# A change to a kernel

A Trainium2 kernel in raw Bass. Each change is traced through the code before it is run; then its result is given, and at the end why.

## The inputs

From the reference program:

~~~python
kernel_name = 'mk_decoder_preln_d2_seqx_r8_6d664f'
~~~

The reference program's inputs, by name, type and shape:

~~~text
x: float32 [2, 512, 128]
ctx_768: float32 [2, 77, 96]
L0_attn_cons_vec: float32 [16]
L0_attn_Wq: float32 [128, 128]
L0_attn_bq: float32 [128]
L0_attn_Wk: float32 [128, 128]
L0_attn_bk: float32 [128]
L0_attn_Wv: float32 [128, 128]
L0_attn_bv: float32 [128]
L0_attn_cg_W: float32 [128, 16]
L0_attn_cg_b: float32 [16]
L0_attn_am_W: float32 [16, 16]
L0_attn_am_b: float32 [16]
L0_attn_ca_Win: float32 [128, 384]
L0_attn_ca_bin: float32 [384]
L0_attn_ca_Wout: float32 [128, 128]
L0_attn_ca_bout: float32 [128]
L0_attn_mc_Win: float32 [128, 384]
L0_attn_mc_bin: float32 [384]
L0_attn_mc_Wout: float32 [128, 128]
L0_attn_mc_bout: float32 [128]
L0_attn_Wo: float32 [128, 128]
L0_attn_bo: float32 [128]
L0_xattn_Wq: float32 [128, 128]
L0_xattn_bq: float32 [128]
L0_xattn_Wk: float32 [96, 128]
L0_xattn_bk: float32 [128]
L0_xattn_Wv: float32 [96, 128]
L0_xattn_bv: float32 [128]
L0_xattn_Wo: float32 [128, 128]
L0_xattn_bo: float32 [128]
L0_ffn_centroids: float32 [8, 128]
L0_ffn_routing_bias: float32 [8]
L0_ffn_Wfc_r: float32 [8, 512, 128]
L0_ffn_Wproj_r: float32 [8, 128, 512]
L0_ffn_Wfc_sh: float32 [2, 512, 128]
L0_ffn_Wproj_sh: float32 [2, 128, 512]
L1_attn_qkv_w: float32 [384, 128]
L1_attn_qkv_b: float32 [384]
L1_attn_proj_w: float32 [128, 128]
L1_attn_proj_b: float32 [128]
L1_xattn_Wq: float32 [128, 128]
L1_xattn_bq: float32 [128]
L1_xattn_Wk: float32 [96, 128]
L1_xattn_bk: float32 [128]
L1_xattn_Wv: float32 [96, 128]
L1_xattn_bv: float32 [128]
L1_xattn_W1: float32 [128, 256]
L1_xattn_b1: float32 [256]
L1_xattn_W2: float32 [256, 128]
L1_xattn_b2: float32 [128]
L1_ffn_Wg: float32 [16, 128]
L1_ffn_W1: float32 [16, 128, 128]
L1_ffn_W2: float32 [16, 64, 128]
L1_ffn_Ws1: float32 [128, 256]
L1_ffn_Ws2: float32 [128, 128]
~~~

## The kernel

This version passes the check below. Parts that the changes do not touch are left out, as marked.

~~~python
from contextlib import ExitStack
import numpy as np
import concourse.bass as bass
from concourse import mybir
F32 = mybir.dt.float32
BF16 = mybir.dt.bfloat16
F32R = mybir.dt.float32r
ALU = mybir.AluOpType
ACT = mybir.ActivationFunctionType
AX = mybir.AxisListType
P = 128
D = 128
NB, S = 2, 512
NT = NB * S // P
TPB = S // P
# ... lines 16 to 43 left out
    def __init__(self, K, tag, banks=(0, 1)):
        self.K, self.tag, self.banks = K, tag, banks
# ... lines 46 to 54 left out
        K, nc = self.K, self.K.nc
        nc.scalar.activation(K.warm[:, :], K.eps[:, :], ACT.Sqrt)
    def stats(self, dve, b):
        K, nc = self.K, self.K.nc
# ... lines 59 to 64 left out
        K, nc = self.K, self.K.nc
# ... lines 66 to 73 left out
        K, nc = self.K, self.K.nc
# ... lines 75 to 81 left out
        K, nc = self.K, self.K.nc
# ... lines 83 to 87 left out
        K, nc = self.K, self.K.nc
# ... lines 89 to 95 left out
        K, nc = self.K, self.K.nc
# ... lines 97 to 110 left out
    def __init__(self, q, k, v, rows, heads, hd, b, key_tiles, q0, k0, out, scale, width, mparts, after=()):
# ... lines 112 to 114 left out
        self.after = after
# ... lines 116 to 176 left out
class Attention:
# ... lines 178 to 183 left out
    def __init__(self, K, tag, jobs, lead, lead_blocks, probs, osb, negmax, prologue=(), extras=None, held=(), evacuate_on_vector=False,
                 busy=(0, 0, 7)):
        self.evacuate_on_vector = evacuate_on_vector
        self.K, self.jobs, self.lead, self.lead_blocks = K, jobs, lead, lead_blocks
# ... lines 188 to 300 left out
        before = self.free_at[step][0]
# ... lines 302 to 313 left out
    def tensor(self, pe):
        K, nc, ps = self.K, self.K.nc, self.K.ps
        for step in self.order:
            kind, u, i = step
            if kind == "K":
                keep_busy(K, i, u)
# ... lines 320 to 384 left out
        nc, ps = self.K.nc, self.K.ps
# ... lines 386 to 436 left out
        nc, ps = self.K.nc, self.K.ps
# ... lines 438 to 485 left out
        self.K, self.items, self.slots, self.bank = K, items, slots, bank
# ... lines 487 to 527 left out
        K, nc, it = self.K, self.K.nc, self.items[n]
        bank = self.bank(n)
# ... lines 530 to 538 left out
        K, nc, it = self.K, self.K.nc, self.items[n]
# ... lines 540 to 566 left out
        K, nc, it = self.K, self.K.nc, self.items[n]
        bank = self.bank(n)
# ... lines 569 to 666 left out
def keep_busy(K, bank, count):
    for _ in range(count):
        K.nc.tensor.matmul(K.ps[:, bank, 3 * P:4 * P], K.squares[:, 0, :], K.squares[:, 1, :], start=True, stop=True,
                           skip_group_check=True)
def turn_tiles(nc, pe, K, src, bank0, ready, sem, first=0, count=NT):
# ... lines 672 to 689 left out
        K = Kernel()
        K.nc = nc
        K.sem = Sems(nc, ctx)
        def sb(name, shape, dt=F32, where=ctx):
            return where.enter_context(nc.sbuf_tensor(name, shape, dt))
        K.ps = ctx.enter_context(nc.psum_tensor("ps", [P, 8, 512], F32))
        K.x_tok = sb("x_tok", [P, NT, D])
        K.h_ft = sb("h_ft", [P, NB * S])
        K.xn = sb("xn", [P, NT, D])
        K.stats = sb("stats", [P, NT, 6])
        K.mv = sb("mv", [P, NT, 2])
        K.std = sb("std", [P, 2, NT])
        K.eps = sb("eps", [P, 1])
        K.warm = sb("warm", [P, 1])
        K.ident = sb("ident", [P, P])
        K.inv = sb("inv", [P, 64])
        K.by_strip = sb("columns_by_strip", [P, len(COLUMNS)])
        K.gate = sb("gate", [P, HALF])
# ... lines 708 to 716 left out
        K.squares = squares_sb
# ... lines 718 to 801 left out
        K, nc, ps, bank = self.K, self.K.nc, self.K.ps, self.bank_of.get(step)
# ... lines 803 to 848 left out
        K, nc = self.K, self.K.nc
# ... lines 850 to 1061 left out
            summed(nc.vector.tensor_tensor(gate_bias[:, :], gate_bias[:, :], col_at["L0_attn_cg_b"], ALU.add))
            dve.wait_ge(ln.turned, NT)
            nc.vector.tensor_copy(K.h_ft[:, HALF:2 * HALF], K.ps[:, ln.banks[1], :]).then_inc(ln.h_by_dve, 1)
            dve.wait_ge(made_v, 5)
            att.weight_chain = Chain(dve, K.sem("weights_quantised"))
            att.vector(dve)
def attention_block(nc, att):
    with nc.Block() as block:
        @block.sync
        def _(sp):
            att.sync(sp)
        @block.scalar
        def _(act):
            att.scalar(act)
        @block.tensor
        def _(pe):
            att.tensor(pe)
        @block.vector
        def _(dve):
            att.vector(dve)
def add_product(nc, dve, K, bank0, bias_row, done, added):
    for b in range(NB):
        tiles = K.x_tok[:, b * TPB:(b + 1) * TPB, :]
        nc.vector.tensor_tensor(tiles, tiles, bias_row.unsqueeze(1).broadcast_to([P, TPB, D]),
                                ALU.add).then_inc(added, 1)
    for b in range(NB):
        dve.wait_ge(added, NB + b)
        dve.wait_ge(done, TPB * (b + 1))
        tiles = K.x_tok[:, b * TPB:(b + 1) * TPB, :]
        nc.vector.tensor_tensor(tiles, tiles, K.ps[:, bank0 + b, :].rearrange("p (t d) -> p t d", d=D),
                                ALU.add).then_inc(added, 1)
def cross_attention_wide(K, sb, st, W, col, row, A, y_ft, tok_a, ft_a, late, ffn0_loaded, rest_loaded):
    nc = K.nc
    wfc, wproj, w1, w2, ws1, ws2, xw1, xw2 = late
    NK = CTX_LEN
    qx = sb("qx", [P, NB * S], F32, st)
    kx = sb("kx", [P, NB * NK], F32, st)
    vx = sb("vx", [NK, NB, D], F32, st)
    sx = sb("sx", [P, NT, NK], F32, st)
    px = sb("px", [NK, NB * S], F32, st)
    st8 = sb("st8", [P, 3, NT], F32, st)
    ln = LayerNorm(K, "ln1")
    n = {k: K.sem("x0_" + k) for k in ("kv_done", "k_out", "v_out", "q_done", "q_out", "s_done", "max_done",
                                       "shifted", "exp_done", "sum_done", "inverted", "normed", "turned", "p_out",
                                       "o_done", "o_out", "y_done", "added")}
    scale = 16.0 ** -0.5
    with nc.Block() as block:
        @block.sync
        def _(sp):
            sp.dma_start(wfc[:, :, :], A["L0_ffn_Wfc"]).then_inc(ffn0_loaded, 16)
            sp.dma_start(wproj[:, :, :], A["L0_ffn_Wproj"]).then_inc(ffn0_loaded, 16)
            sp.dma_start(w1[:, :, :], A["L1_ffn_W1"]).then_inc(rest_loaded, 16)
            sp.dma_start(w2[:, :, :], A["L1_ffn_W2"]).then_inc(rest_loaded, 16)
            sp.dma_start(ws1[:, :], A["L1_ffn_Ws1"]).then_inc(rest_loaded, 16)
            sp.dma_start(ws2[:, :], A["L1_ffn_Ws2"]).then_inc(rest_loaded, 16)
            sp.dma_start(xw1[:, :], A["L1_xattn_W1"]).then_inc(rest_loaded, 16)
            sp.dma_start(xw2[:, :, :], A["L1_xattn_W2"]).then_inc(rest_loaded, 16)
        @block.tensor
        def _(pe):
            nc.tensor.matmul(K.ps[:, 7, 0:NB * NK], W["L0_xattn_Wk"][:, :], y_ft[:, :], start=True,
                             stop=True).then_inc(n["kv_done"], 1)
            for b in range(NB):
# ... lines 1124 to 1134 stand in the diff
                    pe.wait_ge(n["q_out"], i // TPB + 1)
# ... lines 1136 to 1152 stand in the diff
                                 skip_group_check=True).then_inc(n["y_done"], 1)
        @block.scalar
        def _(act):
            act.wait_ge(n["kv_done"], 1)
            nc.scalar.activation(kx[:, :], K.ps[:, 7, 0:NB * NK], ACT.Identity,
                                 bias=col["L0_xattn_bk"]).then_inc(n["k_out"], 1)
            ln.scalar(act)
            for b in range(NB):
                act.wait_ge(n["q_done"], b + 1)
                nc.scalar.activation(qx[:, b * S:(b + 1) * S], K.ps[:, 2 + b, :], ACT.Identity,
                                     bias=col["L0_xattn_bq"]).then_inc(n["q_out"], 1)
            for b in range(NB):
                act.wait_ge(n["shifted"], b + 1)
                tiles = sx[:, b * TPB:(b + 1) * TPB, :]
                nc.scalar.activation(tiles, tiles, ACT.Exp, scale=scale).then_inc(n["exp_done"], 1)
            for b in range(NB):
                act.wait_ge(n["turned"], TPB * (b + 1))
                nc.scalar.copy(px[:, b * S:(b + 1) * S], K.ps[0:NK, b, :]).then_inc(n["p_out"], 1)
            for b in range(NB):
                act.wait_ge(n["o_done"], b + 1)
                nc.scalar.copy(ft_a[:, b * S:(b + 1) * S], K.ps[:, 2 + b, :]).then_inc(n["o_out"], 1)
        @block.vector
        def _(dve):
            ln.vector(dve)
            dve.wait_ge(n["kv_done"], 3)
            nc.vector.tensor_tensor(vx[:, :, :], K.ps[0:NK, 6, 0:NB * D].rearrange("p (b d) -> p b d", b=NB),
                                    row["L0_xattn_bv"][0:NK, :].unsqueeze(1).broadcast_to([NK, NB, D]),
                                    ALU.add).then_inc(n["v_out"], 1)
            for b in range(NB):
                t = slice(b * TPB, (b + 1) * TPB)
                scores = K.ps[:, 4 + b, 0:TPB * NK].rearrange("p (t k) -> p t k", k=NK)
                dve.wait_ge(n["s_done"], TPB * (b + 1))
                nc.vector.tensor_reduce(st8[:, 0, t], scores, AX.X, ALU.max).then_inc(n["max_done"], 1)
                dve.wait_ge(n["max_done"], b + 1)
                nc.vector.tensor_tensor(sx[:, t, :], scores, st8[:, 0, t].unsqueeze(2).broadcast_to([P, TPB, NK]),
                                        ALU.subtract).then_inc(n["shifted"], 1)
            for b in range(NB):
                t = slice(b * TPB, (b + 1) * TPB)
                dve.wait_ge(n["exp_done"], b + 1)
                nc.vector.tensor_reduce(st8[:, 1, t], sx[:, t, :], AX.X, ALU.add).then_inc(n["sum_done"], 1)
                dve.wait_ge(n["sum_done"], b + 1)
                nc.vector.reciprocal(st8[:, 2, t], st8[:, 1, t]).then_inc(n["inverted"], 1)
                dve.wait_ge(n["inverted"], b + 1)
                nc.vector.tensor_tensor(sx[:, t, :], sx[:, t, :],
                                        st8[:, 2, t].unsqueeze(2).broadcast_to([P, TPB, NK]),
                                        ALU.mult).then_inc(n["normed"], 1)
            add_product(nc, dve, K, 4, row["L0_xattn_bo"], n["y_done"], n["added"])
def top2(nc, dve, K, sb, st, tag, E, keys):
    chain = Chain(dve, K.sem(tag + "_top2"))
    down = sb(tag + "_down", [P, NT, E], F32, st)
    hit = sb(tag + "_hit", [P, NT, E], F32, st)
    best = sb(tag + "_best", [P, NT], F32, st)
    hot = [sb(f"{tag}_hot{i}", [P, NT, E], F32, st) for i in range(2)]
    for e in range(E):
        chain(nc.vector.memset(down[:, :, e:e + 1], float(E - e)))
    def run():
        wide = best[:, :].unsqueeze(2).broadcast_to([P, NT, E])
        for i in range(2):
            chain(nc.vector.tensor_reduce(best[:, :], keys, AX.X, ALU.max))
            chain(nc.vector.tensor_tensor(hit[:, :, :], keys, wide, ALU.is_equal))
            chain(nc.vector.tensor_tensor(hit[:, :, :], hit[:, :, :], down[:, :, :], ALU.mult))
            chain(nc.vector.tensor_reduce(best[:, :], hit[:, :, :], AX.X, ALU.max))
# ... lines 1215 to 1270 left out
        self.K, self.W, self.row, self.y_ft = K, W, row, y_ft
# ... lines 1272 to 1290 left out
        K, nc, keys = self.K, self.K.nc, NB * CTX_LEN
# ... lines 1292 to 1298 left out
        K, nc = self.K, self.K.nc
# ... lines 1300 to 1305 left out
        pool.wait_ge(self.n["first"], 1)
        self.K.nc.gpsimd.tensor_tensor(self.parts[:, LOW, :], self.full[:, :], as_f32(self.parts[:, HIGH, :]),
                                       ALU.subtract).then_inc(self.n["second"], 1)
    def values(self, dve, bank):
        K, nc = self.K, self.K.nc
        dve.wait_ge(self.n["made"], self.MADE)
        dve.wait_ge(self.n["first"], 1)
        bias = self.row["L1_xattn_bv"][0:CTX_LEN, :].rearrange("p (h d) -> p h d", d=8)
        for b in range(NB):
            product = K.ps[0:CTX_LEN, bank, 256 + b * D:256 + (b + 1) * D]
            nc.vector.tensor_tensor(self.v[0:CTX_LEN, b, 0, :, 0:8], product.rearrange("p (h d) -> p h d", d=8), bias,
                                    ALU.add).then_inc(self.n["v_out"], 1)
    def load(self, sp):
        n, loads = self.n, 0
        sp.wait_ge(n["made"], 5)
        for c, (_, part) in enumerate(PASSES):
            sp.wait_ge(n[("first", "second")[part]], 1)
            for j in range(4):
                for b in range(NB):
                    sp.dma_start(as_f32(self.k[32 * j + c:32 * j + 32:4, :, j, b * CTX_PAD:b * CTX_PAD + CTX_LEN]),
                                 as_f32(self.parts[32 * j:32 * j + 32, part, b * CTX_LEN:(b + 1) * CTX_LEN])) \
                        .then_inc(n["stacked"], 16)
                    loads += 1
        sp.wait_ge(n["stacked"], 16 * loads)
def experts_gelu(K, sb, st, W, routing_b, wfc, wproj, ffn0_loaded, nc, Q, X, weights, columns_sb):
    E, NS, FT = 8, 2, 4
    ln = LayerNorm(K, "ln2")
    SLOTS, LAG, WS = 6, 3, 3
    hid = sb("hid", [P, SLOTS, 512], F32, st)
    h2 = sb("h2", [P, 2, NB * S], F32R, st)
    wfc2 = sb("wfc2", [P, WS, 2, 512], F32R, st)
    comb = sb("comb", [P, NT, E], F32, st)
    raw = sb("raw", [P, NT, E], F32, st)
    rs = sb("rs", [P, NT, E], F32, st)
    keys = sb("keys", [P, NT, E], F32, st)
    tmp = sb("tmp", [P, NT, E], F32, st)
    g2 = sb("g2", [P, 6, NT], F32, st)
    n = {k: K.sem("f0_" + k) for k in ("raw_done", "biased", "sig1", "sig2", "gathered", "e_done", "comb_ready",
                                       "h_high", "h_low", "w_high", "w_low", "fc_done", "gelu_done", "hid_used",
                                       "residual", "y_read", "constants", "bias_turned", "bias_out", "wT_turned",
                                       "wT_out", "ends")}
    next_ln = LayerNorm(K, "ln3", banks=(6, 7))
    bias0 = COLUMNS.index("L1_attn_bq")
    order = list(range(E, E + NS)) + list(range(E))
    work = [(e, b) for e in order[:-2] for b in range(NB)] + [(e, b) for b in range(NB) for e in order[-2:]]
    final = {b: max(g for g, w in enumerate(work) if w[1] == b) for b in range(NB)}
    before = {g: max([p for p in range(g) if work[p][1] == b], default=None) for g, (_, b) in enumerate(work)}
    M = FT * len(work)
    PER = FT * NB
    ROUTING_AT = 2 * FT
    BIAS_AT = 4 * FT
    CROSS_AT = 6 * FT
    def y_bank(g):
        return g % 2
    def cut_high(act, k):
        if k >= WS:
            act.wait_ge(n["fc_done"], PER * (k - WS + 1))
        nc.scalar.copy(wfc2[:, k % WS, HIGH, :], wfc[:, order[k], :]).then_inc(n["w_high"], 1)
    def cut_low(eng, ops, k):
        eng.wait_ge(n["w_high"], k + 1)
        ops.tensor_tensor(wfc2[:, k % WS, LOW, :], wfc[:, order[k], :], as_f32(wfc2[:, k % WS, HIGH, :]),
                          ALU.subtract).then_inc(n["w_low"], 1)
# ... lines 1368 to 1379 stand in the diff
                if m < NB * FT and m % FT == 0:
                    pe.wait_ge(n["h_low"], b + 1)
                if m >= 4:
                    pe.wait_ge(n["gelu_done"], m - 3)
                if m % FT == 0:
                    pe.wait_ge(n["w_low"], k + 1)
                f = (m % FT) * P
                three_passes(nc, K.ps[:, 2 + m % 4, :], lambda a: wfc2[:, k % WS, a, f:f + P],
                             lambda a: h2[:, a, b * S:(b + 1) * S], True, True).then_inc(n["fc_done"], 1)
            def proj(m):
                g, f = m // FT, m % FT
                e = work[g][0]
                pe.wait_ge(n["gelu_done"], m + 1)
                if f == 0 and g >= 2:
                    pe.wait_ge(n["y_read"], g - 1)
                for i in range(TPB):
                    last = nc.tensor.matmul(K.ps[:, y_bank(g), i * P:(i + 1) * P], hid[:, m % SLOTS, i * P:(i + 1) * P],
                                            wproj[:, FT * e + f, :], start=(f == 0 and i == 0), stop=(f == FT - 1),
                                            skip_group_check=True)
                last.then_inc(n["hid_used"], 1)
            for m in range(M + LAG):
                if m < M:
                    fc(m)
                if m == BIAS_AT:
                    for a in range(3):
                        nc.tensor.transpose(K.ps[0:1, 6, a * P:(a + 1) * P], columns_sb[:, bias0 + a:bias0 + a + 1],
                                            K.ident[:, :]).then_inc(n["bias_turned"], 1)
                if m == BIAS_AT + 4:
                    pe.wait_ge(n["bias_out"], 3)
                    for a in range(WeightQuant.COUNT):
                        nc.tensor.transpose(K.ps[:, 6, a * P:(a + 1) * P], weights.out[:, a, :], K.ident[:, :]) \
                            .then_inc(n["wT_turned"], 1)
                if m == CROSS_AT:
                    pe.wait_ge(n["comb_ready"], 1)
                    X.project(pe, 7)
                if m == M:
                    pe.wait_ge(n["wT_out"], 3)
                    next_ln.turn(pe, 0)
                if m >= LAG:
                    proj(m - LAG)
            pe.wait_ge(X.n["first"], 1)
            pe.wait_ge(X.n["v_out"], NB)
            pe.wait_ge(n["gelu_done"], M)
            pe.wait_ge(n["constants"], 11)
            Q.bias_first(K)
            next_ln.turn(pe, 1)
        @block.scalar
        def _(act):
            def strip_order(tile, source):
                return (tile.rearrange("p (j g d) -> p j g d", j=4, g=4),
                        source.rearrange("p (d g j) -> p j g d", g=4, j=4))
            act.wait_ge(ffn0_loaded, 32)
            cut_high(act, 0)
            ln.scalar(act)
            ln.wait(act)
            for b in range(NB):
                nc.scalar.copy(h2[:, HIGH, b * S:(b + 1) * S], K.h_ft[:, b * S:(b + 1) * S]).then_inc(n["h_high"], 1)
            cut_high(act, 1)
            act.wait_ge(n["biased"], 1)
            nc.scalar.activation(rs[:, :, :], raw[:, :, :], ACT.Sigmoid).then_inc(n["sig1"], 1)
            nc.scalar.activation(keys[:, :, :], tmp[:, :, :], ACT.Sigmoid).then_inc(n["sig2"], 1)
            for m in range(M):
# ... lines 1442 to 1600 left out
        self.K = K
# ... lines 1602 to 1614 left out
        self.K, self.bank, self.n, self.tops, self.ones = K, bank, 2 * w, tops, ones
# ... lines 1616 to 1620 left out
        K, nc, n = self.K, self.K.nc, self.n
        pe.wait_ge(self.reduced, 1)
        nc.tensor.transpose(K.ps[0:n, self.bank, 0:P], ends, K.ident[:, :]).then_inc(self.turned, 1)
        pe.wait_ge(self.diagonal, 1)
        nc.tensor.matmul(K.ps[:, self.bank, P:P + n], self.ones[0:n, :], self.tops[0:n, 1:1 + n], start=True,
                         stop=True, skip_group_check=True).then_inc(self.spread, 1)
    def vector(self, dve, chain):
        K, nc, n = self.K, self.K.nc, self.n
        dve.wait_ge(self.turned, 1)
        chain(nc.vector.tensor_reduce(self.tops[0:n, 0:1], K.ps[0:n, self.bank, 0:P], AX.X, ALU.max))
        nc.vector.tensor_scalar(self.tops[0:n, 1:1 + n], K.ident[0:n, 0:n], self.tops[0:n, 0:1], None, ALU.mult) \
            .then_inc(self.diagonal, 1)
        dve.wait_ge(self.spread, 1)
        return K.ps[:, self.bank, P:P + n]
def quantised_attention(K, sb, st, row, Q, tok_a, ft_a, nc):
    T = NB * S
    q = sb("q_strips", [P, 4, T], BF16, st)
    k = sb("k_strips", [P, 4, T], BF16, st)
    t = sb("qkv_scaled", [P, 3, T], F32, st)
    ints = sb("ints", [P, 2, T], BF16, st)
    x_scaled = sb("x_scaled", [P, T], F32, st)
    xq = sb("xq", [P, T], F32R, st)
    w_high = sb("wq_high", [P, 2, D], F32R, st)
    w_low = sb("wq_low", [P, 2, D], F32R, st)
    w_v = sb("wq_v", [P, D], F32, st)
    o_ints = sb("o_ints", [P, NT, D], BF16, st)
    x_range = Ranges(nc, sb("x_range", [P, 6, 1], F32, st), 1)
    qkv_range = Ranges(nc, sb("qkv_range", [P, 6, 3], F32, st), 3)
    out_range = Ranges(nc, sb("out_range", [P, 6, 1], F32, st), 1)
    tops = sb("tops", [6, 7], F32, st)
    score_scale = sb("score_scale", [P, 1], F32, st)
    mparts = sb("mparts_q", [4, 3, 2, 512], BF16, st)
    n = {x: K.sem("q1_" + x) for x in ("x_scale", "x_quant", "w_high", "w_low", "w_v", "q_done", "k_done", "v_done",
                                       "reduced", "ranges", "q_scaled", "k_scaled", "v_scaled", "k_first", "q_ints0", "k_ints0", "q_ints1", "k_ints1",
                                       "v_ints", "v_ready", "first_strip", "strips", "score_scale", "o_scaled",
                                       "o_ints", "o_turned", "o_out0", "o_out1", "bias_added", "y_done", "added")}
    spread_qkv = Spread(K, "q1_qkv", 0, 3, tops, Q.ones)
    spread_out = Spread(K, "q1_out", 0, 1, tops, Q.ones)
    BANK = Q.BANK
    def half(b):
        return slice(b * S, (b + 1) * S)
    jobs = []
    for b in range(NB):
        for g in range(4):
            for first, count in [(0, 2), (2, 2)] if g == b == 0 else [(0, 4)]:
                jobs.append(StripJob(q, k, Q.v, g, b, tok_a, score_scale, mparts, first, count))
    jobs[0].after = [(n["first_strip"], 2), (n["q_scaled"], 2), (n["v_scaled"], 2)]
    for u in range(2, len(jobs)):
        jobs[u].after = [(n["strips"], 2 * (u - 1))]
    jobs[0].after_b = [(n["k_first"], 1), (n["k_scaled"], 1), (n["v_scaled"], 2)]
    for b in range(NB):
        jobs[5 * b].after_v = [(n["v_ready"], b + 1)]
    att = QuantAttention(K, "attq", jobs, 2, 8, *attention_buffers(sb, "q", st), evacuate_on_vector=True,
                         busy=(12, 2, 1))
    def strip_of(ops, which, g, b):
        return ops.tensor_scalar((q, k)[which][:, g, half(b)], ints[:, which, half(b)], Q.low(which, g),
                                 Q.high(which, g), ALU.max, ALU.min)
    with nc.Block() as block:
        @block.tensor
        def _(pe):
            for b in range(NB):
# ... lines 1682 to 1687 stand in the diff
                    pe.wait_ge(n["x_quant"], b + 1)
                    nc.tensor.matmul(K.ps[:, BANK[a] + b, :], w_high[:, a, :], xq[:, half(b)], start=False, stop=False,
                                     skip_group_check=True)
                    pe.wait_ge(n["w_low"], 1)
                    nc.tensor.matmul(K.ps[:, BANK[a] + b, :], w_low[:, a, :], xq[:, half(b)], start=False, stop=True,
                                     skip_group_check=True).then_inc((n["q_done"], n["k_done"])[a], 1)
            pe.wait_ge(n["w_v"], 1)
            for b in range(NB):
                for i in range(TPB):
                    tokens = slice(b * S + i * P, b * S + (i + 1) * P)
                    last = nc.tensor.matmul(K.ps[:, BANK[2] + b, i * P:(i + 1) * P], as_f32(xq[:, tokens]), w_v[:, :],
                                            start=False, stop=True, skip_group_check=True)
                last.then_inc(n["v_done"], 1)
# ... lines 1701 to 1706 stand in the diff
                                 Q.ident[:, :], start=True, stop=True, skip_group_check=True) \
# ... lines 1708 to 1713 stand in the diff
        @block.scalar
        def _(act):
            act.wait_ge(n["x_scale"], 1)
            scale = x_range.column(Ranges.SCALE)
            nc.scalar.activation(w_high[:, :, :], Q.wT[:, 0:2, :], ACT.Identity, scale=scale).then_inc(n["w_high"], 1)
            nc.scalar.activation(w_v[:, :], Q.wT[:, 2, :], ACT.Identity, scale=scale).then_inc(n["w_v"], 1)
            act.wait_ge(n["ranges"], 1)
            for a, b in ((0, 0), (0, 1), (1, 1), (2, 0), (2, 1)):
                nc.scalar.activation(t[:, a, half(b)], K.ps[:, BANK[a] + b, :], ACT.Identity, bias=Q.round[:, :],
                                     scale=qkv_range.column(Ranges.INV, a)) \
                    .then_inc((n["q_scaled"], n["k_scaled"], n["v_scaled"])[a], 1)
            nc.scalar.activation(K.warm[:, :], K.eps[:, :], ACT.Exp)
            act.wait_ge(n["score_scale"], 1)
            att.scalar(act)
            act.wait_ge(n["o_turned"], TPB)
            nc.scalar.copy(ft_a[:, half(0)], K.ps[:, 4, :]).then_inc(n["o_out0"], 1)
        @block.vector
        def _(dve):
            chain = Chain(dve, K.sem("q1_chain"))
            ends = x_range.tile[:, 0:2, 0]
            chain(nc.vector.scalar_tensor_tensor(out=ends, in0=Q.ends[:, :, 0], scalar=0.0, in1=Q.ends[:, :, 1],
                                                 op0=ALU.max, op1=ALU.max))
            chain(x_range.follow_ints(chain))
            nc.vector.engine_nop().then_inc(n["x_scale"], 1)
            chain(x_range.scaled(nc.vector, x_scaled[:, half(0)], K.h_ft[:, half(0)]))
            x_range.ints(nc.vector, xq[:, half(0)], x_scaled[:, half(0)]).then_inc(n["x_quant"], 1)
            dve.wait_ge(n["w_high"], 1)
            nc.vector.scalar_tensor_tensor(out=w_low[:, :, :], in0=Q.wT[:, 0:2, :], scalar=x_range.column(Ranges.SCALE),
                                           in1=as_f32(w_high[:, :, :]), op0=ALU.mult, op1=ALU.subtract) \
                .then_inc(n["w_low"], 1)
            chain(x_range.scaled(nc.vector, x_scaled[:, half(1)], K.h_ft[:, half(1)]))
            x_range.ints(nc.vector, xq[:, half(1)], x_scaled[:, half(1)]).then_inc(n["x_quant"], 1)
            for a in range(3):
                dve.wait_ge((n["q_done"], n["k_done"], n["v_done"])[a], 2)
                last = qkv_range.reduce(chain, K.ps[:, BANK[a]:BANK[a] + 2, :].rearrange("p b t -> p (b t)"), a)
                if a < 2:
                    chain(last)
            last.then_inc(spread_qkv.reduced, 1)
            ends = spread_qkv.vector(dve, chain).rearrange("p (e a) -> p e a", e=2)
            chain(nc.vector.tensor_scalar(qkv_range.tile[:, 0:2, :], ends, 0.0, None, ALU.max))
            qkv_range.follow_ints(chain).then_inc(n["ranges"], 1)
            dve.wait_ge(n["ranges"], 1)
            qkv_range.scaled(nc.vector, t[:, 1, half(0)], K.ps[:, BANK[1], :], 1).then_inc(n["k_first"], 1)
            dve.wait_ge(n["k_first"], 1)
            qkv_range.ints(nc.vector, ints[:, 1, half(0)], t[:, 1, half(0)], 1).then_inc(n["k_ints0"], 1)
            dve.wait_ge(n["q_scaled"], 1)
            qkv_range.ints(nc.vector, ints[:, 0, half(0)], t[:, 0, half(0)], 0).then_inc(n["q_ints0"], 1)
            dve.wait_ge(n["k_ints0"], 1)
            strip_of(nc.vector, 1, 0, 0).then_inc(n["first_strip"], 1)
            dve.wait_ge(n["q_ints0"], 1)
            strip_of(nc.vector, 0, 0, 0).then_inc(n["first_strip"], 1)
            nc.vector.tensor_scalar(score_scale[:, :], qkv_range.column(Ranges.SCALE, 0),
                                    qkv_range.column(Ranges.SCALE, 1), 8.0 ** -0.5, ALU.mult, ALU.mult) \
                .then_inc(n["score_scale"], 1)
            att.vector(dve)
            dve.wait_ge(*att.free_at["T", len(jobs) - 1, 0][1])
            flat = tok_a[:, :, :].rearrange("p t d -> p (t d)")
            out_range.reduce(chain, flat).then_inc(spread_out.reduced, 1)
            for b in range(NB):
                tiles = K.x_tok[:, b * TPB:(b + 1) * TPB, :]
                nc.vector.tensor_tensor(tiles, tiles, row["L1_attn_proj_b"].unsqueeze(1).broadcast_to([P, TPB, D]),
# ... lines 1775 to 1793 left out
                                               op1=ALU.add).then_inc(n["added"], 1)
        @block.gpsimd
        def _(pool):
            def values(b):
                pool.wait_ge(n["v_scaled"], b + 1)
                tile = t[:, 2, half(b)]
                qkv_range.ints(nc.gpsimd, tile, tile, 2).then_inc(n["v_ints"], 1)
                pool.wait_ge(n["v_ints"], b + 1)
                nc.gpsimd.tensor_scalar(Q.v[:, b, :, :, 0:8], tile.rearrange("p (t h d) -> p t h d", t=TPB, d=8),
                                        qkv_range.column(Ranges.SCALE, 2), None, ALU.mult).then_inc(n["v_ready"], 1)
            def strips(g, b):
                for which in range(2):
                    strip_of(nc.gpsimd, which, g, b).then_inc(n["strips"], 1)
            pool.wait_ge(n["first_strip"], 2)
            strips(1, 0)
            values(0)
            strips(2, 0)
            strips(3, 0)
            for a, scaled, done in ((0, (n["q_scaled"], 2), n["q_ints1"]), (1, (n["k_scaled"], 1), n["k_ints1"])):
                pool.wait_ge(*scaled)
                qkv_range.ints(nc.gpsimd, ints[:, a, half(1)], t[:, a, half(1)], a).then_inc(done, 1)
            pool.wait_ge(n["q_ints1"], 1)
            pool.wait_ge(n["k_ints1"], 1)
            strips(0, 1)
            values(1)
            for g in range(1, 4):
                strips(g, 1)
        @block.sync
        def _(sp):
            att.sync(sp)
def cross_attention_heads(K, sb, st, W, col, row, X, tok_a, ft_a, xw1, xw2, rest_loaded, nc):
    NK = CTX_LEN
    ln = LayerNorm(K, "ln4")
    relu = sb("relu_x", [P, 2, NB * S], F32, st)
    q_high = sb("q_high_x", [P, NB * S], F32R, st)
    q_low = sb("q_low_x", [P, NB * S], F32R, st)
    mparts = sb("mparts_x", [4, 5, 2, 512], F32R, st)
    s = {k: [K.sem(f"x1_{k}{b}") for b in range(NB)] for k in ("projected", "high", "low", "stacked")}
    bias = X.bias("L1_xattn_bq")
    jobs = [CrossJob(X.q, X.k, X.v, 32, list(range(g, g + 4)), 8, b, [(0, NK)], b * S, b * CTX_PAD, tok_a, 8.0 ** -0.5,
                     32, mparts) for b in range(NB) for g in (0, 4, 8, 12)]
    for b in range(NB):
        jobs[4 * b].after = [(s["stacked"][b], 48)]
    att = Attention(K, "attx", jobs, 4, 6, *attention_buffers(sb, "x", st), busy=(6, 2, 7))
    def half(b):
        return slice(b * S, (b + 1) * S)
    def low_part(dve, b):
        dve.wait_ge(s["high"][b], 1)
        nc.vector.scalar_tensor_tensor(out=q_low[:, half(b)], in0=K.ps[:, 4 + b, :], scalar=bias,
                                       in1=as_f32(q_high[:, half(b)]), op0=ALU.add, op1=ALU.subtract) \
            .then_inc(s["low"][b], 1)
    def load(eng, b, which):
        for c in which:
            part = PASSES[c][0]
            eng.wait_ge(s[("high", "low")[part]][b], 1)
            eng.dma_start(as_f32(X.q[c::4, :, half(b)]), as_f32((q_high, q_low)[part][:, half(b)])) \
                .then_inc(s["stacked"][b], 16)
    with nc.Block() as block:
        @block.sync
        def _(sp):
            load(sp, 0, (0, 2))
            load(sp, 1, (0, 1, 2))
# ... lines 1856 to 1861 stand in the diff
                interleaved(nc, K.ps[:, 4 + b, :], W["L1_xattn_Wq"], K.h_ft[:, half(b)], STRIP_SIDES) \
                    .then_inc(s["projected"][b], 1)
            att.tensor(pe)
        @block.scalar
        def _(act):
            ln.scalar(act)
            for b in range(NB):
                act.wait_ge(s["projected"][b], 1)
                nc.scalar.activation(q_high[:, half(b)], K.ps[:, 4 + b, :], ACT.Identity, bias=bias) \
                    .then_inc(s["high"][b], 1)
                if b == 0:
                    load(act, 0, (1,))
            nc.scalar.activation(K.warm[:, :], K.eps[:, :], ACT.Exp)
            att.scalar(act)
        @block.vector
        def _(dve):
            ln.vector(dve)
            for b in range(NB):
                low_part(dve, b)
            att.vector(dve)
    n = {k: K.sem("x1_" + k) for k in ("o_turned", "o_out", "h_done", "h_out", "y_done", "added")}
    with nc.Block() as block:
# ... lines 1884 to 1889 stand in the diff
                for f in range(2):
                    nc.tensor.matmul(K.ps[:, 2 + 2 * b + f, :], xw1[:, f * P:(f + 1) * P],
                                     ft_a[:, b * S:(b + 1) * S], start=True, stop=True).then_inc(n["h_done"], 1)
            for i in range(NT):
                if i % TPB == 0:
                    pe.wait_ge(n["h_out"], 2 * (i // TPB + 1))
                for f in range(2):
                    last = nc.tensor.matmul(K.ps[:, 6 + i // TPB, P * (i % TPB):P * (i % TPB) + P],
                                            relu[:, f, i * P:(i + 1) * P], xw2[:, f, :], start=(f == 0),
                                            stop=(f == 1), skip_group_check=True)
                last.then_inc(n["y_done"], 1)
        @block.scalar
        def _(act):
            for b in range(NB):
                act.wait_ge(n["o_turned"], TPB * (b + 1))
                nc.scalar.copy(ft_a[:, b * S:(b + 1) * S], K.ps[:, b, :]).then_inc(n["o_out"], 1)
            for b in range(NB):
                for f in range(2):
                    act.wait_ge(n["h_done"], 2 * b + f + 1)
                    nc.scalar.activation(relu[:, f, b * S:(b + 1) * S], K.ps[:, 2 + 2 * b + f, :], ACT.Relu,
                                         bias=col[("L1_xattn_b1a", "L1_xattn_b1b")[f]]).then_inc(n["h_out"], 1)
        @block.vector
        def _(dve):
            add_product(nc, dve, K, 6, row["L1_xattn_b2"], n["y_done"], n["added"])
def experts_silu(K, sb, st, W, w1, w2, ws1, ws2, out, rest_loaded, nc, Q):
    E, NP_ = 16, 8
    ln = LayerNorm(K, "ln5")
    SLOTS, LAG, CUTS, PARTS = 6, 3, 3, 72
    SHARED = NB
    sg = sb("sg", [P, 3, 512], F32, st)
    hid = sb("hid1", [P, SLOTS, 512], F32, st)
    h2 = sb("h1_parts", [P, 2, NB * S], F32R, st)
    up2 = sb("up_parts", [P, CUTS, 2, 256], F32R, st)
    comb = sb("comb1", [P, NT, E], F32, st)
    rest = sb("comb1_rest", [P, NT, E], F32, st)
    parts = sb("comb1_parts", [P, NT, PARTS], BF16, st)
    comb_t = sb("comb1_t", [PARTS, NB * S], BF16, st)
    pick = sb("pick1", [PARTS, NP_, 2, 64], BF16, st)
    prob = sb("prob1", [P, NT, E], F32, st)
    tmp = sb("tmp1", [P, NT, E], F32, st)
    red = sb("red1", [P, 3, NT], F32, st)
    n = {k: K.sem("f1_" + k) for k in ("raw_done", "shifted", "exp_done", "comb_ready", "comb_turned", "comb_out",
                                       "made", "padded", "h_high", "h_low", "w_high", "w_low", "ug_done", "silu_done",
                                       "prod_done", "spread", "weighted", "hid_used", "added", "stored")}
    work = [(k, b) for k in range(NP_ + 1) for b in range(NB)]
    M = len(work)
    def bank(m):
        return 2 + 2 * (m % 2)
    def spread_bank(m):
        return 6 + m % 2
    def raw_up(k):
        return ws1[:, :] if k == 0 else w1[:, 2 * (k - 1):2 * k, :].rearrange("p f d -> p (f d)")
    def raw_down(k):
        return ws2[:, :] if k == 0 else w2[:, k - 1, :]
    def cut_high(act, k):
        if k >= CUTS:
            act.wait_ge(n["ug_done"], NB * (k - CUTS + 1))
        nc.scalar.copy(up2[:, k % CUTS, HIGH, :], raw_up(k)).then_inc(n["w_high"], 1)
    def cut_low(dve, k):
        dve.wait_ge(n["w_high"], k + 1)
        nc.vector.tensor_tensor(up2[:, k % CUTS, LOW, :], raw_up(k), as_f32(up2[:, k % CUTS, HIGH, :]),
                                ALU.subtract).then_inc(n["w_low"], 1)
# ... lines 1952 to 1959 stand in the diff
                                     W["L1_ffn_Wg"][:, :], start=True, stop=True,
                                     skip_group_check=True).then_inc(n["raw_done"], 1)
            def up(m):
                k, b = work[m]
                if m < NB:
                    pe.wait_ge(n["h_low"], b + 1)
                if m >= 2:
                    pe.wait_ge(n["prod_done"], m - 1)
                pe.wait_ge(n["w_low"], k + 1)
                for f in range(2):
                    last = three_passes(nc, K.ps[:, bank(m) + f, :],
                                        lambda a: up2[:, k % CUTS, a, f * P:(f + 1) * P],
                                        lambda a: h2[:, a, b * S:(b + 1) * S], True, True)
                last.then_inc(n["ug_done"], 1)
            def spread(m):
                k, b = work[m]
                if m >= SHARED + 2:
                    pe.wait_ge(n["weighted"], m - 2 - SHARED + 1)
                nc.tensor.matmul(K.ps[:, spread_bank(m), :], pick[:, k - 1, :, :].rearrange("p a d -> p (a d)"),
                                 comb_t[:, b * S:(b + 1) * S], start=True, stop=True).then_inc(n["spread"], 1)
            def down(m):
                k, b = work[m]
                if m < SHARED:
                    pe.wait_ge(n["prod_done"], m + 1)
                else:
                    pe.wait_ge(n["weighted"], m - SHARED + 1)
                for i in range(TPB):
                    last = nc.tensor.matmul(K.ps[:, b, i * P:(i + 1) * P], hid[:, m % SLOTS, i * P:(i + 1) * P],
                                            raw_down(k), start=(k == 0 and i == 0), stop=(k == NP_),
                                            skip_group_check=True)
                last.then_inc(n["hid_used"], 1)
            AHEAD = SHARED + 2
            for m in range(M + LAG):
                if m == SHARED:
                    raw()
# ... lines 1995 to 2000 stand in the diff
                        nc.tensor.matmul(K.ps[0:PARTS, 6 + i // TPB, P * (i % TPB):P * (i % TPB) + P],
                                         parts[:, i, :], Q.ident[:, :], start=True, stop=True,
                                         skip_group_check=True).then_inc(n["comb_turned"], 1)
                    pe.wait_ge(n["comb_out"], 2)
                if AHEAD <= m < M:
                    up(m)
                if m == AHEAD - 1:
                    spread(SHARED)
                if AHEAD <= m <= M:
                    spread(m - 1)
                if m >= LAG:
                    down(m - LAG)
        @block.scalar
        def _(act):
            act.wait_ge(rest_loaded, 16 * 6)
            cut_high(act, 0)
            cut_high(act, 1)
            cut_high(act, 2)
            ln.scalar(act)
            ln.wait(act)
            for b in range(NB):
                nc.scalar.copy(h2[:, HIGH, b * S:(b + 1) * S], K.h_ft[:, b * S:(b + 1) * S]).then_inc(n["h_high"], 1)
            for m in range(M):
                if m == SHARED:
                    act.wait_ge(n["shifted"], 1)
                    nc.scalar.activation(prob[:, :, :], prob[:, :, :], ACT.Exp).then_inc(n["exp_done"], 1)
                act.wait_ge(n["ug_done"], m + 1)
                if m >= 3:
                    act.wait_ge(n["prod_done"], m - 2)
                nc.scalar.activation(sg[:, m % 3, :], K.ps[:, bank(m) + 1, :], ACT.Silu).then_inc(n["silu_done"], 1)
                if m == SHARED + 1:
                    for b in range(NB):
                        act.wait_ge(n["comb_turned"], TPB * (b + 1))
                        nc.scalar.copy(comb_t[:, b * S:(b + 1) * S], K.ps[0:PARTS, 6 + b, :]).then_inc(n["comb_out"], 1)
                if m % NB == 1 and m // NB + CUTS <= NP_:
                    cut_high(act, m // NB + CUTS)
        @block.gpsimd
        def _(pool):
            made = Chain(pool, n["made"])
            made(nc.gpsimd.memset(pick[:, :, :, :].rearrange("p k a d -> p (k a d)"), 0.0))
            for part in range(3):
                made(nc.gpsimd.affine_select(out=pick[:, :, :, :], in_=pick[:, :, :, :], compare_op=ALU.not_equal,
                                             fill=1.0, base=-E * part, pattern=[[-2, NP_], [-1, 2], [0, 64]],
                                             channel_multiplier=1))
            nc.gpsimd.memset(parts[:, :, 3 * E:PARTS], 0.0).then_inc(n["padded"], 1)
            for b in range(NB):
                pool.wait_ge(n["h_high"], b + 1)
                ln.wait(pool)
                half = slice(b * S, (b + 1) * S)
                nc.gpsimd.tensor_tensor(h2[:, LOW, half], K.h_ft[:, half], as_f32(h2[:, HIGH, half]),
                                        ALU.subtract).then_inc(n["h_low"], 1)
        @block.sync
        def _(sp):
            for b in range(NB):
                sp.wait_ge(n["added"], b + 1)
                sp.dma_start(out[b].rearrange("(t p) d -> p t d", p=P), K.x_tok[:, b * TPB:(b + 1) * TPB, :]) \
                    .then_inc(n["stored"], 16)
            sp.wait_ge(n["stored"], 32)
        @block.vector
        def _(dve):
            run, chain = top2(nc, dve, K, sb, st, "f1", E, tmp[:, :, :])
# ... lines 2062 to 2189 left out
~~~

## The check

Each version is built for the chip and then run in the instruction-level simulator with its race detector on. The run must end, and the outputs must be finite and agree with the reference within bounds. A version can fail by a data race, a semaphore race, a deadlock, NaN or inf, wrong values, a read of memory that it has not written, or a refusal by the build. The simulator fills memory that was never written with NaN and refuses most reads of bytes that still belong to an earlier tile.

## Change 1, to the kernel above

~~~diff
--- before.py
+++ after.py
@@ -1124,11 +1124,13 @@
                 nc.tensor.matmul(K.ps[0:NK, 6, b * D:(b + 1) * D], y_ft[:, b * NK:(b + 1) * NK],
                                  W["L0_xattn_Wv"][:, :], start=True, stop=True,
                                  skip_group_check=True).then_inc(n["kv_done"], 1)
+            keep_busy(K, 6, 6)
             ln.tensor(pe)
             ln.wait(pe)
             for b in range(NB):
                 nc.tensor.matmul(K.ps[:, 2 + b, :], W["L0_xattn_Wq"][:, :], K.h_ft[:, b * S:(b + 1) * S],
                                  start=True, stop=True).then_inc(n["q_done"], 1)
+            keep_busy(K, 6, 2)
             pe.wait_ge(n["k_out"], 1)
             for i in range(NT):
                 if i % TPB == 0:
@@ -1136,17 +1138,22 @@
                 nc.tensor.matmul(K.ps[:, 4 + i // TPB, (i % TPB) * NK:(i % TPB + 1) * NK], qx[:, i * P:(i + 1) * P],
                                  kx[:, (i // TPB) * NK:(i // TPB + 1) * NK], start=True, stop=True,
                                  skip_group_check=True).then_inc(n["s_done"], 1)
+            keep_busy(K, 6, 10)
             for i in range(NT):
+                if i == TPB:
+                    keep_busy(K, 6, 1)
                 pe.wait_ge(n["normed"], i // TPB + 1)
                 nc.tensor.transpose(K.ps[0:NK, i // TPB, P * (i % TPB):P * (i % TPB) + P], sx[:, i, :],
                                     K.ident[:, :]).then_inc(n["turned"], 1)
             pe.wait_ge(n["v_out"], 1)
             for b in range(NB):
+                keep_busy(K, 6, 1)
                 pe.wait_ge(n["p_out"], b + 1)
                 nc.tensor.matmul(K.ps[:, 2 + b, :], vx[:, b, :], px[:, b * S:(b + 1) * S], start=True,
                                  stop=True).then_inc(n["o_done"], 1)
             for i in range(NT):
                 if i % TPB == 0:
+                    keep_busy(K, 6, 1)
                     pe.wait_ge(n["o_out"], i // TPB + 1)
                 nc.tensor.matmul(K.ps[:, 4 + i // TPB, P * (i % TPB):P * (i % TPB) + P],
                                  ft_a[:, i * P:(i + 1) * P], W["L0_xattn_Wo"][:, :], start=True, stop=True,
@@ -1368,12 +1375,14 @@
     with nc.Block() as block:
         @block.tensor
         def _(pe):
+            keep_busy(K, 6, 8)
             ln.tensor(pe)
             ln.wait(pe)
             for i in range(NT):
                 nc.tensor.matmul(K.ps[:, 7, i * E:(i + 1) * E], K.h_ft[:, i * P:(i + 1) * P],
                                  W["L0_ffn_centroids"][:, :], start=True, stop=True,
                                  skip_group_check=True).then_inc(n["raw_done"], 1)
+            keep_busy(K, 6, 3)
             def fc(m):
                 e, b = work[m // FT]
                 k = order.index(e)
@@ -1682,6 +1691,7 @@
                 nc.tensor.matmul(K.ps[:, BANK[2] + b, :], Q.ones_row[0:1, 0:P],
                                  Q.bias[0:1, 2, :].unsqueeze(1).broadcast_to([1, TPB, D]), start=True, stop=False,
                                  skip_group_check=True)
+            keep_busy(K, 1, 6)
             pe.wait_ge(n["w_high"], 1)
             for a in range(2):
                 for b in range(NB):
@@ -1701,6 +1711,7 @@
             spread_qkv.tensor(pe, qkv_range.tile[:, 0:2, :].rearrange("p e a -> p (e a)"))
             att.tensor(pe)
             spread_out.tensor(pe, out_range.tile[:, 0:2, :].rearrange("p e a -> p (e a)"))
+            keep_busy(K, 6, 6)
             for i in range(NT):
                 pe.wait_ge(n["o_ints"], i // TPB + 1)
                 nc.tensor.matmul(K.ps[:, 4 + i // TPB, P * (i % TPB):P * (i % TPB) + P], o_ints[:, i, :],
@@ -1708,6 +1719,7 @@
                     .then_inc(n["o_turned"], 1)
             for i in range(NT):
                 if i % TPB == 0:
+                    keep_busy(K, 6, 1 - i // TPB)
                     pe.wait_ge((n["o_out0"], n["o_out1"])[i // TPB], 1)
                 nc.tensor.matmul(K.ps[:, 2 + i // TPB, P * (i % TPB):P * (i % TPB) + P], ft_a[:, i * P:(i + 1) * P],
                                  Q.wT[:, 3, :], start=True, stop=True, skip_group_check=True).then_inc(n["y_done"], 1)
@@ -1856,6 +1868,7 @@
             att.sync(sp)
         @block.tensor
         def _(pe):
+            keep_busy(K, 6, 6)
             ln.tensor(pe)
             for b in range(NB):
                 ln.wait_half(pe, b)
@@ -1884,6 +1897,7 @@
         @block.tensor
         def _(pe):
             turn_tiles(nc, pe, K, tok_a, 0, None, n["o_turned"])
+            keep_busy(K, 7, 1)
             pe.wait_ge(rest_loaded, 16 * 6)
             for b in range(NB):
                 pe.wait_ge(n["o_out"], b + 1)
@@ -1952,8 +1966,10 @@
     with nc.Block() as block:
         @block.tensor
         def _(pe):
+            keep_busy(K, 6, 12)
             ln.tensor(pe)
             ln.wait(pe)
+            keep_busy(K, 6, 5)
             def raw():
                 for i in range(NT):
                     nc.tensor.matmul(K.ps[:, 7, i * E:(i + 1) * E], K.h_ft[:, i * P:(i + 1) * P],
@@ -1995,6 +2011,7 @@
                 if m < AHEAD:
                     up(m)
                 if m == AHEAD - 1:
+                    keep_busy(K, 6, 10)
                     pe.wait_ge(n["made"], 4)
                     pe.wait_ge(n["comb_ready"], 1)
                     for i in range(NT):
~~~

### Trace

1. The hunks in diff order. Every `keep_busy(K, bank, count)` issues `count` TensorE matmuls into `K.ps[:, bank, 384:512]`. Each reads `K.squares[:, 0, :]` and `[:, 1, :]`, has `start=True`, and increments nothing.
   - `cross_attention_wide`: bank 6, counts 6, 2, 10, 1 (at i == 4), 1 per b, and 1 at i = 0 and 4.
   - `experts_gelu`: bank 6, counts 8 and 3, around the layer norm and the raw scores.
   - `quantised_attention`: bank 1 count 6; bank 6 count 6; bank 6 count `1 - i // TPB`.
   - `cross_attention_heads`: bank 6 count 6, then bank 7 count 1 in its second block.
   - `experts_silu`: bank 6, counts 12, 5 and 10.

2. Operand legality. The output is 128 fp32 columns, 512 bytes, inside one 2 KiB bank, and P is 128. The same helper is already called by `Attention.tensor` as `keep_busy(K, i, u)`, with attx given `busy=(6, 2, 7)`. The tensor is named on `K`. Its allocation and load are in lines left out, so its first writer cannot be quoted, and no printed line rewrites it.

3. Can a new matmul disturb a semaphore or create a wait cycle? The helper has no `then_inc` and no wait. Counts such as `kv_done` 3, `s_done` 8 and `turned` 8 stay as they were. With i = 4, `1 - i // TPB` is 0 and the loop is empty; with i = 0 it is 1. No deadlock and no semaphore race comes from here.

4. Can `start=True` destroy a live accumulation? The Trainium skill's PSUM page says that it clears the written bits of the whole bank over the quadrants written, leaving other data. The question is therefore whether any bank used has an open group.
   - Wide block: bank 6 holds the two V products, each `start=True, stop=True` in columns 0:128 and 128:256. They are closed groups, and the final product accumulates in banks 4 and 5 only with single matmuls. No bits are needed later.
   - gelu: y uses banks 0 and 1, fc uses 2 to 5, raw uses 7. Bank 6 first gets the bias transposes at m = 16, after both calls in PE order.
   - silu: down uses banks 0 and 1, up uses 2 to 5, raw uses 7, spread uses 6 and 7. Calls of 12 and 5 precede all of these. The call of 10 at m = AHEAD - 1 = 3 precedes the comb transposes and `spread(SHARED)`, which is issued later in the same iteration. Bank 6 holds nothing.

5. Quantised block, bank 1. Groups really are open here: the V bias matmul has `stop=False`, and the q and k matmuls use `start=False`. If `BANK[a] + b` were ever 1, the clear would drop the bias. The definition of `BANK` is not printed. Printed facts narrow it: in the preceding block y occupies banks 0 and 1, the next layer norm has `banks=(6, 7)`, and `Q.bias_first(K)` runs only after `gelu_done` M, when fc banks 2 to 5 are drained. The q and k bias then fits 2 to 5, and V, whose bias is made in this block, fits 6 and 7. `Spread` uses bank 0 while those products are live, and attq already idles on bank 1. Bank 1 is outside the open groups on this reading.

6. Quantised block, bank 6 after attention. Is anyone still reading it? `spread_out.tensor` waits for `reduced`, issued by DVE after the last `free_at` wait and a reduction over all of `tok_a`; every attention output has left PSUM by then. The following work uses banks 4, 5 and then 2, 3. A DVE read of the spread result is in bank 0. No printed reader touches bank 6.

7. Heads block. Bank 6 calls come first in the block, before `ln.tensor` and before projections in banks 4 and 5; DVE and ACT read the layer norm's banks and 4 + b. In the second block, bank 7 is next written by y at i = 4, with `start=(f == 0)`, and `add_product` reads bank 7 only after `done` 8. The single early matmul is ahead of these on PE, and matmuls complete in program order by the TensorE page.

8. Wide block, bank 6 against the DVE read. This is the close one. DVE runs `ln.vector(dve)`, then `dve.wait_ge(n["kv_done"], 3)`, then reads `K.ps[0:NK, 6, 0:256]` into `vx`. PE, after `q_done` 2, issues two matmuls into bank 6, columns 384:512; after the scores it issues ten more. PE waits for `v_out` only later.
   - By bytes: 0:256 and 384:512 fp32 are disjoint, so no element is both read and written.
   - By bank: partitions 0:NK of bank 6 are shared. The PSUM page says that a TensorE write and a VectorE read of one bank and quadrant at one time collide even at disjoint columns. No semaphore separates the pair from the read. The ten are likewise not ordered after `v_out`: `q_out` comes from ACT.

9. Would the accesses coincide in time? The six early matmuls are issued before `ln.tensor`, while DVE is still in the layer norm that precedes its bank 6 read. Next, PE needs `ln.wait` and then two 512-column fp32 matmuls before the pair. DVE goes straight from `ln.vector` to the `vx` add, whose PSUM-source cost is about 120 + 256 cycles at 0.96 GHz, near 0.4 µs. The two Wq matmuls alone take at least 2 × 213 ns at one pass, plus pipeline latency, and the pair follows them. The read probably ends first, but that is timing and not an order. The ten follow ACT's evacuation and the score matmuls, later still. By the transposes, `normed` is after `v_out` on DVE, so the remaining calls are ordered.

10. Weighing. Counts, banks and groups close everywhere except step 8. A check that demands semaphore order per bank would report a data race there; one that compares bytes, or banks at the actual cycles, would not. `values` waits for `first` before it reads bank 7, a possible sign that bank sharing matters. The riskiest access is `keep_busy(K, 6, 2)`. For bytes it is closed by `3 * P:4 * P` against `0:NB * D`; for the bank it is held apart only by the Wq matmuls. The forecast leans to a pass, with a PSUM bank conflict as the main alternative.

Verdict before the run: it passes the check (chance of passing: 62 in 100).

### Result

The version failed with a data race.

~~~text
PsumBankConflict: PSUM bank conflict (core 0): PE WRITE(ps) and the earlier DVE READ(ps) both use PSUM bank 6, partitions 0-31, and nothing orders them: the earlier instruction is DVE instruction #295 and engine PE is only synchronized with DVE instructions through #294.
Prior Instruction I-3132 : DVE TensorTensor wait:S[x0_kv_done]>=3 out=[dt.float32@vx_set:[[256, 77], [1, 256]]] in=[dt.float32@ps_set+3072:[[4096, 77], [1, 256]], dt.float32@bias_rows_set+512:[[1152, 77], [0, 2], [1, 128]]] op=AluOpType.add  update:S[x0_v_out]++1
Current Instruction I-3010 :  PE Matmult out=[dt.float32@ps_set+3456:[[4096, 128], [1, 128]]] in=[dt.float32@square_weights_set+128:[[2048, 128], [1, 128]], dt.float32@square_weights_set:[[2048, 128], [1, 128]]] start_tensor_calc=True stop_tensor_calc=True tile_size=(128, 128) tile_position=(0, 0) 
~~~

## Trying a fix

Step 8 found it: I-3132 is the `vx` add reading bank 6 at +3072, and I-3010 writes +3456, columns 384:512. The first call able to race is the pair; the ten are equally unordered. Bank 7 after `k_out` has no pending reader, avoiding a `v_out` stall.

~~~diff
--- before.py
+++ after.py
@@ -1131,6 +1131,6 @@
                 nc.tensor.matmul(K.ps[:, 2 + b, :], W["L0_xattn_Wq"][:, :], K.h_ft[:, b * S:(b + 1) * S],
                                  start=True, stop=True).then_inc(n["q_done"], 1)
-            keep_busy(K, 6, 2)
             pe.wait_ge(n["k_out"], 1)
+            keep_busy(K, 7, 2)
             for i in range(NT):
                 if i % TPB == 0:
@@ -1139,5 +1139,5 @@
                                  kx[:, (i // TPB) * NK:(i // TPB + 1) * NK], start=True, stop=True,
                                  skip_group_check=True).then_inc(n["s_done"], 1)
-            keep_busy(K, 6, 10)
+            keep_busy(K, 7, 10)
             for i in range(NT):
                 if i == TPB:
~~~

ACT's only bank 7 read is the `kx` activation, which signals `k_out`; both calls now follow that wait, and no later printed line of the block uses bank 7. The remaining bank 6 calls follow `normed`, which DVE signals after the `vx` add, or precede `ln.tensor`. No semaphore count changes. The risk is a second conflict in another block, above all bank 1 or bank 6 around the quantised attention, whose bank map is left out. Chance of passing: 85 in 100.

The patched version passed the check.

The run confirms that no reported conflict remains once both calls use bank 7 behind `k_out`; neither hunk was tested alone, and the patched version was not run on a chip. It cures the fault by removing the shared bank. All the filler matmuls stay, but the pair no longer fills a wait on `k_out`, only the one on `q_out`. That the first call, of six matmuls, precedes the `vx` read rests on left-out layer-norm lines.

## Why change 1 failed

The deciding rule, from the Trainium skill's PSUM page, is that accesses of two engines to PSUM must be ordered by semaphores per bank × quadrant, not per byte. Before the change, PE's last bank 6 writes printed in this block were the two V products, and `dve.wait_ge(n["kv_done"], 3)` put the read after them.

By that page a chip raises a collision and may return wrong data if the accesses coincide. Whether they do here is timing, not run.

The trace in hindsight. Step 8 found the exact pair and stated the right rule: "No semaphore separates the pair from the read." The failure is in steps 9 and 10. Step 9 replaced order by an estimate, "The read probably ends first", and step 10 made the bank "held apart only by the Wq matmuls" while leaning to a pass. Those matmuls are on PE and wait for nothing after `ln.wait(pe)`, so they order nothing against DVE.

The check runs with a race detector, and the printed waits settled the order before the run: `v_out` is the increment of the read, and PE waits for it after both calls.

Step 10 is right that `3 * P:4 * P` against `0:NB * D` closes the bytes. Step 9 is right that the calls from i == 4 on are ordered, through `normed`, which DVE increments after `v_out`.

To carry over. When filler matmuls are added, list every DVE or ACT access to the chosen PSUM bank and quadrant and find the semaphore that orders each one; disjoint columns and likely timing do not count.
